# A change to a kernel

A Trainium2 kernel in raw Bass. Each change is traced through the code before it is run; then its result is given, and at the end why.

## The inputs

From the reference program:

~~~python
kernel_name = 'mk_decoder_preln_d1_seqx_r2_f2cef7'
~~~

The reference program's inputs, by name, type and shape:

~~~text
x: float32 [8, 224, 512]
ctx_1024: float32 [8, 750, 512]
mask_1x1xSxS2_fk0: float32 [1, 1, 224, 750]
L0_attn_qkv_w: float32 [1536, 512]
L0_attn_proj_w: float32 [512, 512]
L0_attn_proj_b: float32 [512]
L0_attn_curvature: float32 [1, 4, 1, 1]
L0_xattn_Wq: float32 [512, 512]
L0_xattn_bq: float32 [512]
L0_xattn_Wk: float32 [512, 512]
L0_xattn_bk: float32 [512]
L0_xattn_Wv: float32 [512, 512]
L0_xattn_bv: float32 [512]
L0_xattn_Wo: float32 [512, 512]
L0_xattn_bo: float32 [512]
L0_ffn_w_q: float32 [512, 2048]
L0_ffn_bn_gamma: float32 [2048]
L0_ffn_bn_beta: float32 [2048]
L0_ffn_keys: float32 [8, 128, 2, 128]
L0_ffn_down_embed: float32 [16384, 512]
L0_ffn_up_embed: float32 [16384, 512]
~~~

## The kernel

This version passes the check below. Parts that the changes do not touch are left out, as marked.

~~~python
from contextlib import ExitStack
import concourse.bass as bass
from concourse import mybir
F32 = mybir.dt.float32
U32 = mybir.dt.uint32
ALU = mybir.AluOpType
ACT = mybir.ActivationFunctionType
AX_X = mybir.AxisListType.X
B, S, D = 8, 224, 512
SC = 750
H, HD = 16, 32
N_SDPA, N_HYP, N_COS = 6, 4, 6
# ... lines 13 to 16 left out
TT = 112
NT = S // TT
CT, NC = 125, SC // 125
HC = SC // 2
HB = 3 * TT
NU = NT * H
# ... lines 23 to 33 left out
        self.sem, self.per = sem, per
    def at(self, b, n):
        return b * self.per + n
# ... lines 37 to 42 left out
NQ = NU // 4
# ... lines 44 to 49 left out
NRING, NSELF = 6, 12
# ... lines 51 to 66 left out
def build_attention(nc, a, x2_dram, x2n_dram, acc, xn_all, xn_t, w_in):
    with ExitStack() as ctx:
# ... lines 69 to 111 left out
        v_c = sb("v_c", [CT, NC, D])
# ... lines 113 to 123 left out
        ring = sb("ring", [TT, NRING, SC])
        flat = ring[:].rearrange("p i n -> p (i n)")
# ... lines 126 to 133 left out
        prob_t = sb("prob_t", [P, 4, 2 * HB])
        prob_s = prob_t[:].rearrange("p i n -> p (i n)")[0:TT, 0:2 * NT * 4 * TT]\
# ... lines 136 to 142 left out
        bank = [ps_s[0][:, 0, :], ps_s[0][:, 1, :], ps_s[1][:, 0, :], ps_s[1][:, 1, :]]
        ps_t = [psum(f"ps_t{i}", [P, 512]) for i in range(2)]
        ps_o = psum("ps_o", [P, 512])
# ... lines 146 to 152 left out
        passed_dve = sem("passed_dve")
        passed_pool = sem("passed_pool")
        w_k_in = sem("w_k_in")
        w_qkv_in = [sem(f"w_qkv_in{part}") for part in range(3)]
        weights_in = sem("weights_in")
        tables_in = sem("tables_in")
        mask_in = sem("mask_in")
        powers_ready = sem("powers_ready")
        x_loaded = steps("x_loaded", 16)
        ctx_loaded = steps("ctx_loaded", 16)
        consts = sem("consts")
        pool_consts = sem("pool_consts")
        var_ready = steps("var_ready", 1 + NT)
        rstd_ready = steps("rstd_ready", 1 + NT)
        xn_ready = steps("xn_ready", 2 * NT)
        xb_ready = steps("xb_ready", 1)
        in_tr = steps("in_tr", NT)
        in_ready = steps("in_ready", NT)
        act_tr = steps("act_tr", NT)
        act_ready = steps("act_ready", 3 * NT)
        k_done = steps("k_done", 2 * KC)
        k_ready = steps("k_ready", 2 * KC)
        qkv_done = steps("qkv_done", 3 * NT)
        rot_parts = steps("rot_parts", 2 * NT)
        rot_ready = steps("rot_ready", 2 * NT)
        vs_ready = steps("vs_ready", NT)
        sq_ready = steps("sq_ready", 2 * NT)
        sq_used = steps("sq_used", 2 * NT)
        sums_ready = steps("sums_ready", 1)
        norms_ready = steps("norms_ready", 1)
        qk_scaled = steps("qk_scaled", 2 * NT)
        qk_tr = steps("qk_tr", 3 * NT)
        q_turned = steps("q_turned", 2 * NT)
        k_turned = steps("k_turned", NT)
        hyp_done = steps("hyp_done", NT)
        arg_ready = steps("arg_ready", N_HYP * NT)
        arg1_ready = steps("arg1_ready", 1)
        hyp_sq_ready = steps("hyp_sq_ready", 1)
        hyp_root_ready = steps("hyp_root_ready", 1)
        hyp_sum_ready = steps("hyp_sum_ready", 1)
        hyp_ln_ready = steps("hyp_ln_ready", 1)
        hyp_scaled = steps("hyp_scaled", 1)
        s_done = steps("s_done", N_SDOT // 4)
        s_shifted = steps("s_shifted", NU)
        p_ready = steps("p_ready", NU)
        p_tr = steps("p_tr", TURNS[-1])
        pt_ready = steps("pt_ready", TURNS[-1])
        pv_done = steps("pv_done", NQ)
        so_ready = steps("so_ready", NQ)
        inv_ready = steps("inv_ready", 2 * NT)
        inv_spread_done = steps("inv_spread_done", 2 * NT)
        proj_done = steps("proj_done", 2 * NT)
        x1_ready = steps("x1_ready", NT)
        x1b_ready = steps("x1b_ready", 1)
        v_done = steps("v_done", NC)
        v_ready = steps("v_ready", NC)
        q2_done = steps("q2_done", KC)
        q2_ready = [steps(f"q2_ready{i}", KC // 2) for i in range(2)]
        cs_done = steps("cs_done", 2 * NQ)
        cs_masked = steps("cs_masked", NU)
        cs_shifted = steps("cs_shifted", NU)
        cp_ready = steps("cp_ready", NU)
        cp_tr = steps("cp_tr", 2 * NU)
        cpt_ready = steps("cpt_ready", 2 * NU)
        cpv_done = steps("cpv_done", NQ)
        co_ready = steps("co_ready", NQ)
        x2_ready = steps("x2_ready", NT)
        x2_stored = steps("x2_stored", 16)
        x2_var_ready = steps("x2_var_ready", 1)
        x2_rstd_ready = steps("x2_rstd_ready", 1)
        x2n_ready = steps("x2n_ready", NT)
        x2n_stored = steps("x2n_stored", 16)
        acc_in = sem("acc_in")
        first_w_in = sem("first_w_in")
        xn_in = [sem(f"xn_in{g}") for g in range(AHEAD_TILES // 2)]
        xt_turned = sem("xt_turned")
        xt_ready = sem("xt_ready")
        def head_rows_of(h):
            return slice(HD * (h % 4), HD * (h % 4 + 1))
        def out_rows(i):
# ... lines 233 to 238 stand in the diff
        x2_v = x2_dram.rearrange("(b t p) d -> b p t d", p=TT, t=NT)
        x2n_v = x2n_dram.rearrange("(b t p) d -> b p t d", p=TT, t=NT)
        ctx_v = a["ctx_t"].rearrange("b (c p) s -> b p c s", p=P)
        def batch_of(view, b):
            return view[bass.ds(b, 1)].rearrange("o p t d -> (o p) t d")
        last = B - 1
        block = ctx.enter_context(nc.Block())
        @block.sync
        def _(sp):
            def weight(dst, src, loaded):
                sp.dma_start(dst[:], src.rearrange("(c p) n -> p c n", p=P)).then_inc(loaded, 16)
            def next_inputs(b):
                sp.wait_ge(xb_ready.sem, xb_ready.at(b, 1))
                sp.wait_ge(xn_ready.sem, xn_ready.at(b, NT))
                sp.dma_start(x_in[:], batch_of(x_v, b + 1)).then_inc(x_loaded.sem, 16)
                sp.wait_ge(v_done.sem, v_done.at(b, NC))
                sp.wait_ge(k_done.sem, k_done.at(b, 2 * KC))
                sp.dma_start(ctx_t[:], batch_of(ctx_v, b + 1)).then_inc(ctx_loaded.sem, 16)
            def store(b):
                sp.wait_ge(x2_ready.sem, x2_ready.at(b, NT))
                sp.dma_start(batch_of(x2_v, b), x2[:]).then_inc(x2_stored.sem, 16)
            def store_normed(b):
                sp.wait_ge(x2n_ready.sem, x2n_ready.at(b, NT))
                sp.dma_start(batch_of(x2n_v, b), x2_n).then_inc(x2n_stored.sem, 16)
            def experts_in():
                sp.wait_ge(qkv_done.sem, qkv_done.at(last, 3 * NT))
                sp.wait_ge(x2_stored.sem, 16 * B)
                for g in range(AHEAD_TILES // 2):
                    n = slice(2 * g, 2 * g + 2)
                    sp.dma_start(acc[:, n, :], x2_dram.rearrange("(n p) d -> p n d", p=P)[:, n, :]).then_inc(acc_in, 16)
                sp.wait_ge(q2_done.sem, q2_done.at(last, KC))
                sp.wait_ge(x2n_stored.sem, 16 * (B - 1))
                for g in range(AHEAD_TILES // 2):
                    n = slice(2 * g, 2 * g + 2)
                    sp.dma_start(xn_all[:, n, :], x2n_dram.rearrange("(n p) d -> p n d", p=P)[:, n, :])\
                        .then_inc(xn_in[g], 16)
                first_w = a["ffn_wq"].rearrange("(c p) (f n) -> f p c n", p=P, n=P)[bass.ds(0, 1)]
                sp.dma_start(w_in[:, 0:KC * P].rearrange("p (c n) -> p c n", c=KC), first_w.rearrange("o p c n -> (o p) c n"))\
                    .then_inc(first_w_in, 16)
            sp.dma_start(x_in[:], batch_of(x_v, 0)).then_inc(x_loaded.sem, 16)
            for part in range(3):
                cols = slice(part * D, (part + 1) * D)
                sp.dma_start(w_qkv[:, :, cols], a["w_qkv_t"].rearrange("(c p) n -> p c n", p=P)[:, :, cols])\
                    .then_inc(w_qkv_in[part], 16)
            weight(w_k, a["wk"], w_k_in)
            sp.dma_start(ctx_t[:], batch_of(ctx_v, 0)).then_inc(ctx_loaded.sem, 16)
            for dst, src in ((w_v, "wv"), (w_proj, "w_proj_t"), (w_q, "wq"), (w_o, "wo")):
                weight(dst, a[src], weights_in)
            next_inputs(0)
            for b in range(B - 2):
                store(b)
                store_normed(b)
                next_inputs(b + 1)
            store(B - 2)
            store_normed(B - 2)
            experts_in()
            store(B - 1)
            sp.wait_ge(acc_in, 16 * (AHEAD_TILES // 2))
            sp.wait_ge(first_w_in, 16)
            sp.wait_ge(x2_stored.sem, 16 * (B + 1))
        @block.tensor
        def _(pe):
            def turn_in(b, t):
                pe.wait_ge(xn_ready.sem, xn_ready.at(b, t + 1))
                out = (ps_y, ps_o)[t]
                for c in range(KC):
                    mm = nc.tensor.transpose(out[:, c * TT:(c + 1) * TT], x_n[:, t, c * P:(c + 1) * P],
                                             ident[0:TT, 0:TT])
                mm.then_inc(in_tr.sem, 1)
            def front_bank(n):
                return ps_o if n == 1 else ps_y
            def qkv(b, n, part=None):
                j = QKV_ORDER[n]
                t, third = j // 3, j % 3
                if part != 1:
                    pe.wait_ge(in_ready.sem, in_ready.at(b, NT if n == 1 else t + 1))
                    if n == 2:
                        pe.wait_ge(rot_parts.sem, rot_parts.at(b, 1))
                    elif n in (3, 4):
                        pe.wait_ge(rot_parts.sem, rot_parts.at(b, n))
                    elif n == 5:
# ... lines 320 to 326 left out
            def keys_group(b, g):
# ... lines 328 to 331 left out
                elif g == 1:
                    pe.wait_ge(vs_ready.sem, vs_ready.at(b, 2))
                elif g in (3, 4):
                    pe.wait_ge(q_turned.sem, q_turned.at(b, 2 * (g - 2)))
                elif g == 7:
# ... lines 337 to 345 left out
            def turn_qk(b, g):
# ... lines 347 to 350 left out
                elif r == 1:
# ... lines 352 to 358 left out
            def front(b, q, place):
                if b is None:
                    return
                for stage, part in FRONT_PE.get((q, place), ()):
                    if stage == "qkv":
                        qkv(b, part)
                    elif stage == "qkv_half":
                        qkv(b, part, 0)
                    elif stage == "qkv_rest":
                        qkv(b, part, 1)
                    elif stage == "keys":
# ... lines 370 to 379 left out
                        mm = nc.tensor.matmul(bank[hh][0:TT, 0:nk], q_s[rows, c, t * TT:(t + 1) * TT],
                                              keys_t[rows, c, 0:nk], start=(c == KC - 1), stop=(c == KC))
                mm.then_inc(hyp_done.sem, 1)
            def spread_sums(b, k):
                for t in range(NT):
                    pe.wait_ge(inv_ready.sem, inv_ready.at(b, NT * k + t + 1))
                    for c in range(KC):
                        mm = nc.tensor.transpose(spread_out(k, t)[:, c * TT:(c + 1) * TT],
                                                 inv_wide[:, t, c * P:(c + 1) * P], ident[0:TT, 0:TT])
                    mm.then_inc(inv_spread_done.sem, 1)
            def project(out, w, t, kc):
                mm = nc.tensor.matmul(out[0:TT, :], act_t[:, kc, t * TT:(t + 1) * TT], w[:, kc, :],
                                      start=(kc == 0), stop=(kc == KC - 1))
                if kc == KC - 1:
                    mm.then_inc(proj_done.sem, 1)
            def values_group(b, j, prev, parts=range(KC)):
                if parts[0] == 0:
                    if j == 0:
                        pe.wait_ge(k_ready.sem, k_ready.at(b, 7))
                    elif j == 1 and prev is not None:
                        pe.wait_ge(x2_ready.sem, x2_ready.at(prev, NT))
                    else:
                        pe.wait_ge(v_ready.sem, v_ready.at(b, j))
                for kc in parts:
                    mm = nc.tensor.matmul(ps_y[0:CT, :], ctx_t[:, kc, j * CT:(j + 1) * CT], w_v[:, kc, :],
                                          start=(kc == 0), stop=(kc == KC - 1))
                if parts[-1] == KC - 1:
                    mm.then_inc(v_done.sem, 1)
            def cross_out(prev, t):
                pe.wait_ge(act_ready.sem, act_ready.at(prev, 2 * NT + t + 1))
                if t == 1:
                    pe.wait_ge(x2_ready.sem, x2_ready.at(prev, 1))
                elif prev is not last:
                    pe.wait_ge(v_ready.sem, v_ready.at(prev + 1, 1))
                for kc in range(KC):
                    project(ps_y, w_o, t, kc)
            def self_scores(b, s):
                t, c = SELF_QUADS[s]
                nk = (t + 1) * TT
                if s == 0:
                    pe.wait_ge(arg_ready.sem, arg_ready.at(b, N_HYP * NT))
                else:
                    pe.wait_ge(s_shifted.sem, s_shifted.at(b, 4 * s))
                for i in range(4):
                    rows = head_rows_of(i)
                    mm = nc.tensor.matmul(bank[i][0:TT, 0:nk], q_s[rows, c, t * TT:(t + 1) * TT],
                                          keys_t[rows, c, 0:nk], start=True, stop=True)
                mm.then_inc(s_done.sem, 1)
            def self_turn(b, s):
                t, c = SELF_QUADS[s]
                pe.wait_ge(p_ready.sem, p_ready.at(b, 4 * s + 4))
                if s >= 1:
                    pe.wait_ge(pt_ready.sem, pt_ready.at(b, TURNS[s]))
                for j in range(t + 1):
                    for i in range(4):
                        mm = nc.tensor.transpose(ps_t[j][0:TT, i * TT:(i + 1) * TT],
                                                 rows_s[:, (4 * s + i) % NSELF, j * TT:(j + 1) * TT], ident[0:TT, 0:TT])
                    mm.then_inc(p_tr.sem, 1)
            def self_weigh(b, s, prev):
                t, c = SELF_QUADS[s]
                pe.wait_ge(pt_ready.sem, pt_ready.at(b, TURNS[s + 1]))
                if s >= 1:
                    pe.wait_ge(so_ready.sem, so_ready.at(b, s))
                elif prev is not None:
                    pe.wait_ge(co_ready.sem, co_ready.at(prev, NQ))
                for j in range(t + 1):
                    for i in range(4):
                        h = 4 * c + i
                        mm = nc.tensor.matmul(out_rows(i), v_s[:, j, h * HD:(h + 1) * HD],
                                              prob_s[:, s % 2, j, i, :], start=(j == 0), stop=(j == t))
                mm.then_inc(pv_done.sem, 1)
            def cross_scores(b, q, part):
                t, c = q % NT, q // NT
                if part == 1 or q >= 1:
                    pe.wait_ge(cs_masked.sem, cs_masked.at(b, 4 * q + 2 * part))
                for i in range(4):
                    rows = head_rows_of(i)
                    mm = nc.tensor.matmul(bank[i][0:TT, 0:HC], q_t[rows, c, t * TT:(t + 1) * TT],
                                          k_t[rows, c, part * HC:(part + 1) * HC], start=True, stop=True)
                mm.then_inc(cs_done.sem, 1)
# ... lines 460 to 470 stand in the diff
                if q >= 1:
                    pe.wait_ge(co_ready.sem, co_ready.at(b, q))
                else:
                    pe.wait_ge(so_ready.sem, so_ready.at(b, NQ))
                for j in range(NC):
                    if j % 3 == 0:
                        pe.wait_ge(cpt_ready.sem, cpt_ready.at(b, 8 * q + 6 + j // 3 + 1))
                    for i in range(4):
                        h = q // NT * 4 + i
                        mm = nc.tensor.matmul(out_rows(i), v_c[:, j, h * HD:(h + 1) * HD],
                                              prob_t[0:CT, i, j * TT:(j + 1) * TT], start=(j == 0),
                                              stop=(j == NC - 1))
                mm.then_inc(cpv_done.sem, 1)
            def fill(b, s, prev):
                if s in (1, 2):
                    if prev is not None:
                        cross_out(prev, s - 1)
                elif 3 <= s < NC + 1:
                    values_group(b, s - 2, prev)
                elif s == NC + 1:
                    keys_group(b, 7)
            def middle(b, prev):
                pe.wait_ge(q_turned.sem, q_turned.at(b, 2 * NT))
                pe.wait_ge(k_turned.sem, k_turned.at(b, NT))
                pe.wait_ge(k_ready.sem, k_ready.at(b, 6))
                if prev is not None:
                    pe.wait_ge(cs_masked.sem, cs_masked.at(prev, NU))
                hyp_scores(b, 0)
                if prev is not None:
                    cross_weigh(prev, NQ - 2)
                hyp_scores(b, 1)
                if prev is not None:
                    for u in (NU - 4, NU - 3):
                        cross_turn(prev, u)
                self_scores(b, 0)
                keys_group(b, 6)
                if prev is not None:
                    for u in (NU - 2, NU - 1):
                        cross_turn(prev, u)
                    cross_weigh(prev, NQ - 1)
                self_scores(b, 1)
                values_group(b, 0, prev)
                if prev is not None:
                    spread_sums(prev, 1)
                for s in range(1, NQ + 2):
                    if 2 <= s < N_SDOT // 4:
                        self_scores(b, s)
                    fill(b, s, prev)
                    if 1 <= s <= NQ:
                        if s == 1 and prev is not None:
                            pe.wait_ge(act_ready.sem, act_ready.at(prev, 3 * NT))
                        self_turn(b, s - 1)
                    if s >= 2:
                        self_weigh(b, s - 2, prev)
                pe.wait_ge(k_ready.sem, k_ready.at(b, 2 * KC))
                spread_sums(b, 0)
                for t in range(NT):
                    pe.wait_ge(act_ready.sem, act_ready.at(b, t + 1))
                    for kc in range(KC):
                        project(bank[t], w_proj, t, kc)
                values_group(b, NC - 1, prev, range(KC - 1))
                for t in range(NT):
                    pe.wait_ge(xn_ready.sem, xn_ready.at(b, NT + t + 1))
                    for c in range(KC):
                        mm = nc.tensor.transpose(ps_t[t][:, c * TT:(c + 1) * TT], x_n[:, t, c * P:(c + 1) * P],
                                                 ident[0:TT, 0:TT])
                    mm.then_inc(act_tr.sem, 1)
                values_group(b, NC - 1, prev, range(KC - 1, KC))
                pe.wait_ge(act_ready.sem, act_ready.at(b, 2 * NT))
                for c in range(KC):
                    for kc in range(KC):
                        mm = nc.tensor.matmul(bank[c][:, 0:S], w_q[:, kc, c * P:(c + 1) * P], act_t[:, kc, :],
                                              start=(kc == 0), stop=(kc == KC - 1))
                    mm.then_inc(q2_done.sem, 1)
            def turn_ahead(n):
                pe.wait_ge(xn_in[n // 2], 16)
                if n == 0:
                    pe.wait_ge(v_ready.sem, v_ready.at(last, NC))
                else:
                    pe.wait_ge(xt_ready, n)
# ... lines 551 to 553 left out
            def cross(b, following):
                if following is not None:
# ... lines 556 to 559 left out
                for q in range(NQ):
                    for half in range(2):
                        u = 4 * q - 4 + 2 * half
                        front(following, q, 2 * half)
                        if q >= 2 and following is None:
# ... lines 565 to 576 left out
            for q in range(NQ):
                for place in range(4):
                    for stage, part in FRONT_PE.get((q, place), ()):
                        if stage in ("qkv", "qkv_half"):
                            pe.wait_ge(w_qkv_in[QKV_ORDER[part] % 3], 16)
                        elif stage == "keys" and part == 0:
# ... lines 583 to 600 left out
        def _(dve):
# ... lines 602 to 621 left out
            def rotate(b, r):
# ... lines 623 to 628 left out
                out = (ps_o if r == 1 else ps_y)[0:TT, :]
# ... lines 630 to 668 left out
            def front(b, q, place):
                if b is None:
                    return
                for stage, part in FRONT_DVE.get((q, place), ()):
                    if stage == "rotate":
                        rotate(b, part)
                    elif stage == "add_squares":
                        add_squares(b, part)
                    elif stage == "close_sums":
                        close_sums(b)
                    elif stage == "factors":
                        factors(b)
                    elif stage == "scale_qk":
# ... lines 682 to 684 left out
            def inputs_in(b):
                for t in range(NT):
                    act_out(b, t, (ps_y, ps_o)[t], in_tr, in_ready)
            def values_out(b, j):
                dve.wait_ge(v_done.sem, v_done.at(b, j + 1))
                nc.vector.tensor_tensor(v_c[:, j, :], ps_y[0:CT, :], bv[0:CT, :], ALU.add)\
# ... lines 691 to 699 left out
            def outputs(b, k):
                done, heads = ((so_ready, q_s), (co_ready, q_t))[k]
# ... lines 702 to 750 left out
            def fill(b, s, prev):
                if s in (1, 2):
                    if prev is not None:
                        residual_2(prev, s - 1)
                elif 3 <= s < NC + 1:
                    values_out(b, s - 2)
                if s == 3 and prev is not None:
                    output_stats(prev)
                if s == NC and prev is not None:
                    output_normed(prev)
            def middle(b, prev):
                if prev is not None:
# ... lines 763 to 765 left out
                if prev is not None:
# ... lines 767 to 769 left out
                if prev is not None:
# ... lines 771 to 777 left out
                if prev is not None:
# ... lines 779 to 782 left out
                if prev is not None:
# ... lines 784 to 797 left out
            def tail(b):
# ... lines 799 to 810 left out
                for t in range(NT):
                    act_out(b, t, ps_t[t], act_tr, act_ready)
# ... lines 813 to 816 left out
            def masked(b, q, part, pair):
# ... lines 818 to 821 left out
                if u >= NRING and part == 0:
                    dve.wait_ge(cp_tr.sem, cp_tr.at(b, 2 * (u + 2 - NRING)))
                nc.vector.scalar_tensor_tensor(ring[:, u % NRING:u % NRING + 2, cols], ps_s[pair][0:TT, :, 0:HC],
                                               1.0 / SQRT_HD, spread(mask[:, t, cols], 1, 2), ALU.mult, ALU.mult)\
                    .then_inc(cs_masked.sem, 1)
            def shifted(b, u):
# ... lines 828 to 830 left out
                row = ring[:, u % NRING, :]
# ... lines 832 to 837 left out
            def cross(b, following):
                if b >= 1:
                    dve.wait_ge(x2n_stored.sem, x2n_stored.at(b - 1, 16))
                if following is not None:
# ... lines 842 to 844 left out
                if following is not None:
                    front_norm(following)
                queries_out(b, 3)
                if following is not None:
# ... lines 849 to 894 left out
        def _(act):
# ... lines 896 to 906 left out
            def values(b, t):
                act.wait_ge(qkv_done.sem, qkv_done.at(b, 2 * NT + t + 1))
                nc.scalar.copy(v_s[:, t, :], ps_y[0:TT, :]).then_inc(vs_ready.sem, 1)
# ... lines 910 to 914 left out
                                     bias=bk[:, c:c + 1]).then_inc(k_ready.sem, 1)
            def queries_turned(b, g):
                t, r = g // 3, g % 3
                act.wait_ge(qk_tr.sem, qk_tr.at(b, g + 1))
                cols = slice(t * TT, (t + 1) * TT)
                if r == 0:
                    last = nc.scalar.copy(q_s[:, 0:KC, cols],
                                          ps_y[:, 0:KC * TT].rearrange("p (c n) -> p c n", n=TT))
                else:
                    nc.scalar.copy(q_s[:, KC, cols], ps_y[:, 0:TT])
                    last = nc.scalar.copy(keys_t[:, KC, cols], ps_y[:, TT:2 * TT])
                last.then_inc(q_turned.sem, 1)
            def front(b, q, place):
                if b is None or (q, place) not in FRONT_ACT:
                    return
                stage, part = FRONT_ACT[q, place]
                if stage == "values":
                    values(b, part)
                elif stage == "keys_out":
                    keys_out(b, part)
                else:
                    queries_turned(b, part)
            def self_out(b, s):
                t, c = SELF_QUADS[s]
                act.wait_ge(pv_done.sem, pv_done.at(b, s + 1))
                nc.scalar.copy(q_s[:, c, t * TT:(t + 1) * TT], ps_o[:, 0:TT]).then_inc(so_ready.sem, 1)
            def cross_quad_out(b, q):
                act.wait_ge(cpv_done.sem, cpv_done.at(b, q + 1))
                nc.scalar.copy(q_t[:, q // NT, q % NT * TT:(q % NT + 1) * TT], ps_o[:, 0:TT]).then_inc(co_ready.sem, 1)
            def self_turned(b, s):
                t, c = SELF_QUADS[s]
                if s >= 2:
                    act.wait_ge(pv_done.sem, pv_done.at(b, s - 1))
                for j in range(t + 1):
                    act.wait_ge(p_tr.sem, p_tr.at(b, TURNS[s] + j + 1))
                    nc.scalar.copy(prob_s[:, s % 2, j], ps_t[j][0:TT, 0:4 * TT]
                                   .rearrange("p (i n) -> p i n", i=4)).then_inc(pt_ready.sem, 1)
            def middle(b):
                for s in range(NQ):
                    for u in range(4 * s, 4 * s + 4):
                        t, h = UNITS[u]
                        nk = (t + 1) * TT
                        if u == ROOT_AT:
                            act.wait_ge(hyp_sq_ready.sem, hyp_sq_ready.at(b, 1))
                            nc.scalar.activation(hyp, hyp, ACT.Sqrt).then_inc(hyp_root_ready.sem, 1)
                        if u == LN_AT:
                            act.wait_ge(hyp_sum_ready.sem, hyp_sum_ready.at(b, 1))
                            nc.scalar.activation(hyp, hyp, ACT.Ln).then_inc(hyp_ln_ready.sem, 1)
                        act.wait_ge(s_shifted.sem, s_shifted.at(b, u + 1))
                        row = rows_s[:, u % NSELF, 0:nk]
                        nc.scalar.activation(row, row, ACT.Exp,
                                             bias=neg_max[:, u:u + 1], scale=-1.0,
                                             accum_out=row_sums[:, 0, t * H + h:t * H + h + 1]).then_inc(p_ready.sem, 1)
                    if s >= 1:
                        self_turned(b, s - 1)
                    if s >= 2:
                        self_out(b, s - 2)
                    if s == NQ - 1:
                        keys_out(b, 7)
                self_turned(b, NQ - 1)
                for s in (NQ - 2, NQ - 1):
                    self_out(b, s)
                for c in range(0, KC, 2):
                    act.wait_ge(q2_done.sem, q2_done.at(b, c + 1))
                    nc.scalar.activation(q_t[:, c, :], bank[c][:, 0:S], ACT.Identity, bias=bq[:, c:c + 1])\
                        .then_inc(q2_ready[0].sem, 1)
            def cross_exp(b, u):
                t, h = cross_unit(u)
                act.wait_ge(cs_shifted.sem, cs_shifted.at(b, u + 1))
                row = ring[:, u % NRING, :]
                nc.scalar.activation(row, row, ACT.Exp, bias=neg_max[:, u:u + 1], scale=-1.0,
                                     accum_out=row_sums[:, 1, t * H + h:t * H + h + 1]).then_inc(cp_ready.sem, 1)
            def arg_plus_one(b):
                act.wait_ge(arg_ready.sem, arg_ready.at(b, N_HYP * NT))
                nc.scalar.activation(hyp, arg, ACT.Identity, bias=ones[:]).then_inc(arg1_ready.sem, 1)
            def turned_ahead(n):
                act.wait_ge(xt_turned, n + 1)
                nc.scalar.copy(xn_t[:, :, n * P:(n + 1) * P], ps_y[:].rearrange("p (c n) -> p c n", c=KC)).then_inc(xt_ready, 1)
            def cross_turned(b, u):
                for i in range(2):
# ... lines 995 to 1001 stand in the diff
                    if q >= 1:
                        for u in range(4 * q - 4, 4 * q):
                            cross_exp(b, u)
                            if u == 4 * q - 2 and (q, 0) in FRONT_FIRST:
                                front(following, q, 0)
                    if q >= 2:
                        cross_quad_out(b, q - 2)
                    for place in range(4):
                        if q >= 1 and place in (0, 2):
                            cross_turned(b, 4 * q - 4 + place)
                        if q >= 2 and place in (0, 2) and following is None:
                            turned_ahead(2 * (q - 2) + place // 2)
                        if (q, place) not in FRONT_FIRST:
                            front(following, q, place)
                        if q >= 1 and place in (1, 3):
                            cross_turned(b, 4 * q - 4 + place)
                for u in (NU - 4, NU - 2):
                    cross_exp(b, u)
                    cross_exp(b, u + 1)
                    if u == NU - 4:
                        cross_quad_out(b, NQ - 2)
                    elif following is not None:
                        arg_plus_one(following)
                    cross_turned(b, u)
                    if u == NU - 2 and following is not None:
                        keys_out(following, 6)
                    cross_turned(b, u + 1)
                cross_quad_out(b, NQ - 1)
            for q in range(NQ):
                for place in range(4):
                    front(0, q, place)
            arg_plus_one(0)
            keys_out(0, 6)
            middle(0)
            for b in range(B - 1):
                cross(b, b + 1)
                middle(b + 1)
            cross(B - 1, None)
        @block.gpsimd
        def _(pool):
            nc.gpsimd.memset(ident[:], 0.0).then_inc(pool_consts, 1)
            pool.wait_ge(pool_consts, 1)
            nc.gpsimd.affine_select(out=ident[:], in_=ident[:], compare_op=ALU.not_equal, fill=1.0, base=0,
                                    pattern=[[-1, P]], channel_multiplier=1).then_inc(pool_consts, 1)
            pool.wait_ge(powers_ready, 1)
            def masks():
                nc.gpsimd.memset(causal[:], 0.0).then_inc(pool_consts, 1)
                pool.wait_ge(pool_consts, 3)
                nc.gpsimd.affine_select(out=causal[:], in_=causal[:], compare_op=ALU.is_ge, fill=NEG, base=TT,
                                        pattern=[[-1, S]], channel_multiplier=1).then_inc(pool_consts, 1)
                pool.wait_ge(consts, 2)
            def root(b, n, cols):
                pool.wait_ge(var_ready.sem, var_ready.at(b, n + 1))
                nc.gpsimd.tensor_tensor(rstd[:, cols], var_eps[:, cols], minus_half[:, cols], ALU.pow)\
                    .then_inc(rstd_ready.sem, 1)
            def with_bias(b, following):
                pool.wait_ge(x1_ready.sem, x1_ready.at(b, NT))
                if following is not None:
                    pool.wait_ge(hyp_sq_ready.sem, hyp_sq_ready.at(following, 1))
                nc.gpsimd.tensor_tensor(x_b[:], x1[:], spread(bo[0:TT, :], 1, NT), ALU.add)\
                    .then_inc(x1b_ready.sem, 1)
            def front(b):
                root(b, 0, slice(0, NT))
                for r in range(2 * NT):
                    pool.wait_ge(rot_parts.sem, rot_parts.at(b, r + 1))
                    nc.gpsimd.tensor_tensor(qk[:, r, 0:D], rot_a[:, r % 2, :], rot_b, ALU.add)\
                        .then_inc(rot_ready.sem, 1)
                    pool.wait_ge(rot_ready.sem, rot_ready.at(b, r + 1))
                    heads = qk[:, r, N_SDPA * HD:D]
                    nc.gpsimd.tensor_tensor(squares[:, r % 2, :], heads, heads, ALU.mult).then_inc(sq_ready.sem, 1)
                pool.wait_ge(sums_ready.sem, sums_ready.at(b, 1))
                nc.gpsimd.tensor_tensor(norms[:].rearrange("p r h -> p (r h)"), sums[:].rearrange("p r h -> p (r h)"),
                                        half[:], ALU.pow).then_inc(norms_ready.sem, 1)
            def middle(b, prev):
                if prev is not None:
                    with_bias(prev, b)
                pool.wait_ge(hyp_root_ready.sem, hyp_root_ready.at(b, 1))
                nc.gpsimd.tensor_tensor(hyp, hyp, arg, ALU.add).then_inc(hyp_sum_ready.sem, 1)
                pool.wait_ge(hyp_ln_ready.sem, hyp_ln_ready.at(b, 1))
                pool.sem_inc(passed_pool, 1)
# ... lines 1082 to 1085 left out
                if prev is not None:
# ... lines 1087 to 1089 left out
                if prev is not None:
# ... lines 1091 to 1121 left out
def build_experts(nc, a, out, x2_dram, acc, xn_all, xn_t, w_in, ident):
    with ExitStack() as ctx:
# ... lines 1124 to 1152 left out
        at = sb("at", [P, NTF, TOP], U32)
# ... lines 1154 to 1339 left out
        def _(pe):
            def project(head, half, i):
# ... lines 1342 to 1344 left out
                if part == 0:
# ... lines 1346 to 1348 left out
                    elif n == 1 and c < 2:
                        pe.wait_ge(xn_t_ready, NTF - AHEAD_TILES)
                    elif n == 1:
                        pe.wait_ge(q_ready, c - 1)
                    elif n == 2:
# ... lines 1354 to 1420 left out
        def _(dve):
# ... lines 1422 to 1451 left out
            def pairs(head, part, n0=0, n1=NTF):
# ... lines 1453 to 1459 left out
                elif part == 1:
# ... lines 1461 to 1468 left out
            def choice(head, part, n0=0, n1=NTF):
# ... lines 1470 to 1478 left out
                elif part == 1:
# ... lines 1480 to 1483 left out
                elif part == 2:
# ... lines 1485 to 1487 left out
                elif part == 3:
# ... lines 1489 to 1502 left out
            def steps(head, k):
                for stage, half, part in DVE_STEPS.get(k, ()):
                    if stage == "count":
                        count(head, half, part)
                    elif stage == "affine":
                        affine(head, half)
                    elif stage == "search":
                        search(head, half, part)
                    elif stage == "pairs":
# ... lines 1512 to 1584 left out
        def _(act):
# ... lines 1586 to 1599 left out
            def steps(head, k):
                for stage, half, part in ACT_STEPS.get(k, ()):
                    if stage == "root":
                        root(head, half)
                    elif stage == "affine":
# ... lines 1605 to 1623 left out
            def turned(n):
                act.wait_ge(xn_turned, n - AHEAD_TILES + 1)
                nc.scalar.copy(xn_t[:, :, n * P:(n + 1) * P], ps_out[n % 2][:].rearrange("p (c n) -> p c n", c=KC))\
# ... lines 1627 to 1688 left out
~~~

## The check

Each version is built for the chip and then run in the instruction-level simulator with its race detector on. The run must end, and the outputs must be finite and agree with the reference within bounds. A version can fail by a data race, a semaphore race, a deadlock, NaN or inf, wrong values, a read of memory that it has not written, or a refusal by the build. The simulator fills memory that was never written with NaN and refuses most reads of bytes that still belong to an earlier tile.

## Change 1, to the kernel above

~~~diff
--- before.py
+++ after.py
@@ -233,6 +233,11 @@
             return ps_o[HD * i:HD * (i + 1), 0:TT]
         def spread_out(k, t):
             return ((bank[2], bank[3]), ps_t)[k][t]
+        turn_bank = (ps_t[0][:, 0:HB], ps_t[1][:, 0:HB], ps_o[:, TT:TT + HB])
+        def turn_place(n):
+            return n % 2 if n < 8 else (0, 1, 2, 0, 1, 2, 0, 1)[n % 8]
+        def turn_before(n):
+            return n - (2 if n < 8 or n % 8 < 2 else 3)
         def cross_unit(u):
             return u // 4 % NT, u // (4 * NT) * 4 + u % 4
         x_v = a["x"].rearrange("b (t p) d -> b p t d", p=TT)
@@ -460,11 +465,15 @@
             def cross_turn(b, u):
                 pe.wait_ge(cp_ready.sem, cp_ready.at(b, u + 1))
                 for i in range(2):
-                    if u >= 1:
-                        pe.wait_ge(cpt_ready.sem, cpt_ready.at(b, 2 * u - 1 + i))
+                    n = 2 * u + i
+                    out = turn_bank[turn_place(n)]
+                    if turn_place(n) == 2 and n % 8 == 2:
+                        pe.wait_ge(co_ready.sem, co_ready.at(b, u // 4))
+                    elif u >= 1:
+                        pe.wait_ge(cpt_ready.sem, cpt_ready.at(b, turn_before(n) + 1))
                     for j in range(3):
                         o = (3 * i + j) * CT
-                        mm = nc.tensor.transpose(ps_t[i][0:CT, j * TT:(j + 1) * TT], ring[:, u % NRING, o:o + CT],
+                        mm = nc.tensor.transpose(out[0:CT, j * TT:(j + 1) * TT], ring[:, u % NRING, o:o + CT],
                                                  ident[0:TT, 0:TT])
                     mm.then_inc(cp_tr.sem, 1)
             def cross_weigh(b, q):
@@ -995,7 +1004,7 @@
                     act.wait_ge(cp_tr.sem, cp_tr.at(b, 2 * u + i + 1))
                     if u >= 4 and u % 4 == 0 and i == 0:
                         act.wait_ge(cpv_done.sem, cpv_done.at(b, u // 4))
-                    nc.scalar.copy(prob_t[0:CT, u % 4, i * HB:(i + 1) * HB], ps_t[i][0:CT, 0:HB])\
+                    nc.scalar.copy(prob_t[0:CT, u % 4, i * HB:(i + 1) * HB], turn_bank[turn_place(2 * u + i)][0:CT, :])\
                         .then_inc(cpt_ready.sem, 1)
             def cross(b, following):
                 for q in range(NQ):
~~~

### Trace

**Step 1. The diff in order.**
- Helpers: `turn_bank` holds three views, `ps_t[0][:, 0:HB]`, `ps_t[1][:, 0:HB]` and `ps_o[:, TT:TT + HB]` (columns 112 to 447). `turn_place(n)` and `turn_before(n)` index turn half `n = 2 * u + i`.
- `cross_turn` (PE): the destination becomes `turn_bank[turn_place(n)]`. The wait on `cpt_ready` changes, and for place 2 with `n % 8 == 2` it is replaced by a wait on `co_ready`.
- `cross_turned` (ACT): the source becomes the same view. The destination `prob_t` and the increment of `cpt_ready` stay.

**Step 2. Shapes and legality.** HB = 336, so 112 + 336 = 448 fp32 columns, inside the 512 of one bank. Each transpose writes `out[0:CT, j*TT:(j+1)*TT]`, at most column 336 of the view. The ACT source is [125, 336] and the destination `i * HB:(i + 1) * HB` has the same width. ScalarE may read PSUM and PE may write it. Starts are multiples of four bytes, and the elements are fp32. Slicing a view a second time is legal, as with `bank[hh][0:TT, 0:nk]`. Legal.

**Step 3. Table of places.** NU = 32, so n runs 0 to 63.
- n = 0..7: places 0,1,0,1,0,1,0,1.
- n = 8..15: 0,1,2,0,1,2,0,1. The same row repeats for 16..23 and on to 56..63.

Does `turn_before` name the last user of the same place?
- n = 2 gives 0, n = 7 gives 5: right. The wait value is n - 1, which equals the old `2 * u - 1 + i`, so quad 0 is unchanged.
- n = 8 gives 6 (place 0), n = 9 gives 7 (place 1): right.
- n = 11 gives 8 (0), 12 gives 9 (1), 13 gives 10 (2), 14 gives 11 (0), 15 gives 12 (1): right.
- n = 16 gives 14 (0), n = 17 gives 15 (1): right. For n = 56, 57 it gives 54, 55; for 61 it gives 58; for 63 it gives 60.

The wait value is `turn_before(n) + 1`. ACT increments `cpt_ready` once per n in order, each on the finished copy, so the copy of that earlier half is complete before the overwrite.

**Step 4. First entry to place 2 in a quad.** n = 10: u = 5, `co_ready.at(b, 1)`. That count comes from `cross_quad_out(b, 0)`, the ACT copy of `ps_o[:, 0:TT]`. Hence the PE write into the bank starts after that read, which matters because the Trainium skill's PSUM page makes the bank, rather than the address, the unit of collision. n = 34: u = 17, count 4, quads 0 to 3 copied out. n = 58: u = 29, count 7, quads 0 to 6.

Could ACT still be reading n = 13 when n = 18 writes? The wait is `co_ready.at(b, 2)`, so quad 1 was weighed. `cross_weigh(b, 1)` waits for `cpt_ready` 8 + 6 + 1 = 15 at j = 0, which includes half 13. Ordered.

**Step 5. The weigh against the turn halves.** `cross_weigh(b, q)` writes `ps_o` columns 0:112 with `start=(j == 0)`. Its first wait is 8q + 7, so halves 8q+2 and 8q+5 have been read before its first write. The last, q = 7: count 63 covers 58 and 61; at j = 3 it waits for 64. The bits that `start` clears hold no open group of the turns, and these transposes do not accumulate. The reverse question is whether a transpose falls inside the weigh's accumulation. The matmuls of one weigh are consecutive in its loop, so none does.

**Step 6. Is weigh(q-2) issued before turn u = 4q-3?** If not, the new wait would hang. The loop in PE `cross` has lines 565 to 576 left out. The version that passes settles it: old turn u = 4q-3, i = 0, waited for `cpt_ready` 2u - 1 = 8q - 7, the copy of half 8q-8. ACT makes that copy only after `cpv_done.at(b, u // 4)` = q - 1, namely weigh(q-2). PE is in order, so weigh(q-2) must already precede turn 4q-3.

In `middle`, the order is printed: `cross_weigh(prev, NQ - 2)`, then turns 28 and 29, then 30 and 31, then weigh 7. So n = 58 finds weigh 6 issued. n = 61 has no weigh between it and 58.

**Step 7. Does waiting on `co_ready` lengthen a cycle?** ACT calls `cross_quad_out(b, q - 2)` before `cross_turned(b, 4 * q - 4)`; in the tail, `cross_quad_out(b, NQ - 2)` comes before `cross_turned(b, 28)`. The old wait needed a copy that stands after the quad copy on the same queue. The new wait therefore asks for an earlier event. DVE `masked` waits on `cp_tr` for ring slots; turn 4q-3 already depended on the same chain through the exponentials. No new cycle. All other new `cpt_ready` values are at or below the old ones.

**Step 8. Other users of `ps_o`.** `turn_in(b, 1)`, DVE `inputs_in` with t == 1, `qkv` with n == 1 and DVE `rotate` with r == 1 use it for the following batch. The stage table is left out. Could one of these fall after n = 10, in loop trip q = 2? `turn_in` waits only for `xn_ready`, and `qkv` n == 1 only for `in_ready`; neither waits for `co_ready`. Placed after weigh(0), either would collide with ACT's copy in the version that passes, so they stand before it. DVE's read by `rotate` must likewise be ordered before weigh(0). `rot_parts.at(b, n)` at n = 3 gives such an order. Turn n = 10 follows weigh(0) on PE and inherits it. Quad 0 keeps to `ps_t`, so trip q = 1 has no access to `ps_o` from a turn.

For the last batch `turned_ahead` reads `ps_y`, untouched. In the next `middle`, `self_weigh(b, 0)` waits for `co_ready.at(prev, NQ)`, after weigh 7.

**Step 9. What leaned on the old, tighter wait?** `spread_sums(prev, 1)` writes `ps_t` with only `inv_ready` printed. It follows weigh 7, whose j = 3 wait of 64 covers the copies of 62 and 63. `self_turn(b, 0)` comes later. The ring slots are released by `cp_tr`, still incremented by each half's last transpose, whose completions come in issue order. `prob_t` is written by ACT after the unchanged `cpv_done` wait. A left-out front stage in `ps_y` might have leaned on the lag being one half shorter; the printed stages wait on their own counters (`vs_ready`, `q_turned`, `rot_parts`), and nothing printed shows such a dependence.

**Step 10. Semaphore meaning.** `co_ready` is incremented by ACT alone, in order, and PE adds only a reader. Counts for batch b are offset by b · 8, and `co_ready.at(prev, 7)` in `middle` uses prev. No other increment can meet it early.

**Step 11. Weighing.** The table, the waits and the queue orders agree for the first, middle and last quads. The riskiest new access is the transpose of n = 8k + 2 into the bank that ACT copies the previous quad from; `pe.wait_ge(co_ready.sem, co_ready.at(b, u // 4))` closes it, and the weigh's `8 * q + 6 + j // 3 + 1` closes the way back. The remaining doubt is the unseen front schedule. The forecast is a pass.

Verdict before the run: it passes the check (chance of passing: 90 in 100).

### Result

The version passed the check. It also gave the right result on a Trainium2 chip.

## Why change 1 passed

A near version failed with a data race:

~~~text
PsumBankConflict: PSUM bank conflict (core 0): Activation READ(ps_o) and the earlier PE WRITE(ps_o) both use PSUM bank 6, partitions 0-31, and nothing orders them: the earlier instruction is PE instruction #375 and engine Activation is only synchronized with PE instructions through #372.
Prior Instruction I-654 :  PE Matmult out=[dt.float32@ps_o_set+336:[[512, 125], [1, 112]]] in=[dt.float32@ident_set:[[128, 112], [1, 112]], dt.float32@ring_set+3250:[[4500, 112], [1, 125]]] start_tensor_calc=True stop_tensor_calc=True is_transpose=True tile_size=(128, 128) tile_position=(0, 0)  update:S[cp_tr]++1
[cut]
~~~

From that version to this one:

~~~diff
--- before.py
+++ after.py
@@ -236,9 +236,7 @@
         turn_bank = (ps_t[0][:, 0:HB], ps_t[1][:, 0:HB], ps_o[:, TT:TT + HB])
         def turn_place(n):
-            return n % 2 if n < 8 else (n - 6) % 3
+            return n % 2 if n < 8 else (0, 1, 2, 0, 1, 2, 0, 1)[n % 8]
         def turn_before(n):
-            if n < 2 or n == 8:
-                return None
-            return n - 2 if n < 8 else n - 3
+            return n - (2 if n < 8 or n % 8 < 2 else 3)
         def cross_unit(u):
             return u // 4 % NT, u // (4 * NT) * 4 + u % 4
@@ -468,7 +466,10 @@
                 pe.wait_ge(cp_ready.sem, cp_ready.at(b, u + 1))
                 for i in range(2):
-                    out, before = turn_bank[turn_place(2 * u + i)], turn_before(2 * u + i)
-                    if before is not None:
-                        pe.wait_ge(cpt_ready.sem, cpt_ready.at(b, before + 1))
+                    n = 2 * u + i
+                    out = turn_bank[turn_place(n)]
+                    if turn_place(n) == 2 and n % 8 == 2:
+                        pe.wait_ge(co_ready.sem, co_ready.at(b, u // 4))
+                    elif u >= 1:
+                        pe.wait_ge(cpt_ready.sem, cpt_ready.at(b, turn_before(n) + 1))
                     for j in range(3):
                         o = (3 * i + j) * CT
~~~

The risky place is bank `ps_o`. Columns 0 to 111 hold a quad's weighted output until ACT copies them in `cross_quad_out`; turn halves now use columns 112 to 447. Different columns do not help: the Trainium skill's PSUM page counts a collision per bank and quadrant, and the message names "PSUM bank 6, partitions 0-31".

The near version gave place `(n - 6) % 3`, which is 2 for n = 8, and `turn_before(8)` returned None, so the only wait left there was the one on `cp_ready`, which asks for `cross_exp(b, 4)`; ACT runs that before `cross_quad_out(b, 0)`. The message fits: the read offset 3250 is 4 * 750 + 250, ring slot 4, i = 0, j = 2, and out offset 336 is 112 + 2 * 112. That fits the last transpose of u = 4, n = 8, the first turn in slot 4 (the slot returns at u = 10, 16, 22 and 28). ACT was synchronized through #372, while the three transposes end at #375. The read is likely `cross_quad_out(b, 0)`.

Now n = 8 and 9 go to `ps_t`, and the first half in `ps_o` is n = 10. `pe.wait_ge(co_ready.sem, co_ready.at(b, u // 4))` orders it after the ACT copy, with value 1. Half 13 waits on half 10. Going back, the first `cpt_ready` wait in `cross_weigh`, 8q + 7, covers halves 8q + 2 and 8q + 5 before the bank is written again.

The trace in hindsight. The forecast was right. Step 4 decided it: n = 10, 34 and 58 wait for `co_ready` counts 1, 4 and 7, which recount correctly, as do the place table of step 3 and the order argument of step 6 (8q - 7 is the copy of half 8q - 8, which follows `cpv_done` q - 1).

One wording is false, in step 5: "Its first wait is 8q + 7". The first wait of `cross_weigh` is on `co_ready` (or `so_ready` for q = 0); 8q + 7 is its first `cpt_ready` wait. The conclusion stands.

Step 8 placed `turn_in`, `qkv` and `rotate` by inference, since the schedule lines are left out. Its reason, that after weigh(0) either "would collide with ACT's copy", does not follow: a `cpt_ready` wait of an intervening turn could order such a stage after the copy. Step 9 left a doubt over front stages. The simulator pass shows no conflict there under the race detector; the chip run shows a right result.

To carry over. When a PSUM bank gets a second user in other columns, check that its first write in each round waits for the other engine's read of that bank, and that the way back is covered too.
